# A change to a kernel

A Trainium2 kernel in raw Bass. Each change is traced through the code before it is run; then its result is given, and at the end why.

## The inputs

From the reference program:

~~~python
kernel_name = 'mk_adj_ffn_d2_adj_r2_04e87b'
~~~

The reference program's inputs, by name, type and shape:

~~~text
x: float32 [8, 1024, 128]
adj: int32 [8, 1024, 1024]
L0_gnn_W: float32 [128, 128]
L0_gnn_a: float32 [256, 1]
L0_ffn_gamma: float32 [128]
L0_ffn_beta: float32 [128]
L0_ffn_Wr: float32 [128, 8]
L0_ffn_br: float32 [8]
L0_ffn_W1: float32 [8, 128, 256]
L0_ffn_b1: float32 [8, 256]
L0_ffn_W2: float32 [8, 256, 128]
L0_ffn_b2: float32 [8, 128]
L1_gnn_W: float32 [128, 128]
L1_gnn_a: float32 [32]
L1_ffn_Wr: float32 [128, 8]
L1_ffn_br: float32 [8]
L1_ffn_ln_g: float32 [8, 128]
L1_ffn_ln_b: float32 [8, 128]
L1_ffn_W1: float32 [8, 128, 512]
L1_ffn_b1: float32 [8, 512]
L1_ffn_W2: float32 [8, 512, 128]
L1_ffn_b2: float32 [8, 128]
~~~

## The kernel

This version passes the check below. Parts that the changes do not touch are left out, as marked.

~~~python
import concourse.bass as bass
from concourse import mybir
from contextlib import ExitStack
P = 128
B, N, D = 8, 1024, 128
NT = N // P
HALF = N // 2
EPS = 1e-5
FP32, FP32R, BF16 = mybir.dt.float32, mybir.dt.float32r, mybir.dt.bfloat16
FP8, I32, U32 = mybir.dt.float8e4, mybir.dt.int32, mybir.dt.uint32
ALU = mybir.AluOpType
ACT = mybir.ActivationFunctionType
AX = mybir.AxisListType
def wait(eng, s, v):
    if not isinstance(v, int) or v > 0:
        eng.wait_ge(s, v)
# ... lines 17 to 41 left out
E = 8
# ... lines 43 to 47 left out
def router(nc, sb, sem, K, L, px, Wr, br, W1, b1, W2, b2, gamma, beta, RB, ex=None, padt=None, G=None):
# ... lines 49 to 54 left out
    S = lambda n: sem(f"r{L}_{n}")
# ... lines 56 to 94 left out
    upper, ones = T("upper", [P, P], BF16), T("ones", [P, P], BF16)
# ... lines 96 to 142 left out
    def pool_setup(pool):
# ... lines 144 to 149 left out
        pool.memset(ones[:, :], 1.0).then_inc(s_c, 1)
# ... lines 151 to 216 left out
    def dve_choose(dve, c):
# ... lines 218 to 231 left out
        for k in range(2):
            v, q = (lg, lg2)[k], r0 + 1 + 5 * k
            dve.reduce_max(top[:, k, :], v[:, :, :], AX.X).then_inc(s_r, 1)
# ... lines 235 to 239 left out
            dve.tensor_reduce(low[:, k, :], cand[:, k, :, :], AX.X, ALU.min).then_inc(s_r, 1)
# ... lines 241 to 250 left out
    def dve_place(dve, c):
# ... lines 252 to 271 left out
        dve.tensor_reduce(posf[:, :, :], pk[:, :, :, :], AX.X, ALU.add).then_inc(s_r, 1)
        dve.wait_ge(s_r, c * NR + 12)
        dve.tensor_copy(pos[:, v, :, :], posf[:, :, :]).then_inc(s_pos, 1)
    def dve_table(dve):
# ... lines 276 to 284 left out
        dve.reduce_sum(nbk[:, :], over[:, :, :], AX.X).then_inc(s_t, 1)
# ... lines 286 to 288 left out
        dve.reduce_sum(cbi[:, :], cum[:, :, :], AX.X).then_inc(s_t, 1)
# ... lines 290 to 295 left out
        dve.reduce_sum(tb[:, 0:2, :], G[:, :, :, :], AX.X).then_inc(s_t, 1)
# ... lines 297 to 330 left out
    def pe_prefix(pe, c):
        pe.wait_ge(s_oh, 2 * c + 2)
        pe.matmul(px[1][:, 0:(NT + 1) * E], upper[:, :], ohb[:, :, :], start=True, stop=False)
        for t in range(NT):
            ins = pe.matmul(px[1][:, (t + 1) * E:(NT + 1) * E], ones[:, :], ohb[:, t, :].unsqueeze(1).to_broadcast([P, NT - t, E]), start=False, stop=(t == NT - 1))
# ... lines 336 to 367 left out
def phase_route(nc, sb, pb, sem, K, L, Wr, br, W1, b1, W2, b2, gamma, beta):
    px = [pb(f"r{L}_px{i}", [P, 512], FP32) for i in range(2)]
    R = router(nc, sb, sem, K, L, px, Wr, br, W1, b1, W2, b2, gamma, beta, 3)
# ... lines 371 to 421 left out
def phase_blocks(nc, sb, pb, sem, K, L, Wr, br, W1, b1, W2, b2, gamma, beta):
# ... lines 423 to 430 left out
    S = lambda n: sem(f"f{L}_{n}")
# ... lines 432 to 446 left out
    s_X = [S(f"X{i}") for i in range(XB)]
# ... lines 448 to 517 left out
                xb = x_sb[:, b * NT:(b + 1) * NT, :]
                dve.tensor_tensor(xb, xb, yb[:, b % 2, :, 0, :], ALU.add).then_inc(s_add, 1)
                dve.wait_ge(s_add, 2 * b + 1)
                dve.tensor_tensor(xb, xb, yb[:, b % 2, :, 1, :], ALU.add).then_inc(s_add, 1)
        @block.tensor
        def _(pe):
            def transpose_block(i):
                pe.wait_ge(s_X[i % XB], 16 * (i // XB + 1))
                wait(pe, s_XT, 2 * (i - 1))
                for r in range(4):
                    ins = pe.transpose(xps[i % 2][:, r * P:(r + 1) * P], Xb[:, i % XB, r, 0:D], ident[:, :])
                ins.then_inc(s_xp, 1)
            def hidden(m):
                i, k = m // HB, m % HB
                t, sl = i % TR, slice(k * P, (k + 1) * P)
                if k == 0:
                    pe.wait_ge(s_wl, i + 1)
                    pe.wait_ge(s_XTl, i + 1)
                wait(pe, s_g, m - 3)
                pe.matmul(hps[m % 4][:, :], w1h[:, t, sl], XTh[:, t, :], start=True, stop=False)
                pe.matmul(hps[m % 4][:, :], w1h[:, t, sl], XTl[:, t, :], start=False, stop=False)
                pe.matmul(hps[m % 4][:, :], w1l[:, t, sl], XTh[:, t, :], start=False, stop=True).then_inc(s_h, 1)
            def outputs(m):
                i, k = m // HB, m % HB
                pe.wait_ge(s_g, m + 1)
                if k == 0:
                    wait(pe, s_yt, i - 1)
                for r in range(4):
                    ins = pe.matmul(ops[i % 2][:, r, :], g[:, m % GS, r * P:(r + 1) * P], w2[:, i % WB, k, :], start=(k == 0 and r == 0), stop=(k == HB - 1 and r == 3))
                ins.then_inc(s_y, 1)
            for i in range(AHEAD):
                transpose_block(i)
            for m in range(NM + SKEW):
                if m < NM:
                    hidden(m)
                    if m % HB == 0 and m // HB + AHEAD < NB:
                        transpose_block(m // HB + AHEAD)
                if m >= SKEW:
                    outputs(m - SKEW)
        @block.scalar
        def _(act):
            def split_x(i):
                act.wait_ge(s_xp, i + 1)
                act.wait_ge(s_W[i % WB], 48 * (i // WB + 1))
                scale, bias = ex[:, i % WB, HB:HB + 1], ex[:, i % WB, HB + 1:HB + 2]
                wait(act, s_h, (i - TR + 1) * HB)
                act.activation(XTh[:, i % TR, :], xps[i % 2][:, :], ACT.Identity, scale=scale, bias=bias).then_inc(s_XT, 1)
                wait(act, s_XTl, i - 1)
                act.activation(XTf[:, i % 2, :], xps[i % 2][:, :], ACT.Identity, scale=scale, bias=bias).then_inc(s_XT, 1)
            def split_w(i):
                act.wait_ge(s_W[i % WB], 48 * (i // WB + 1))
                wait(act, s_h, (i - TR + 1) * HB)
                act.activation(w1h[:, i % TR, :], w1[:, i % WB, :], ACT.Copy).then_inc(s_wh, 1)
            for i in range(AHEAD):
                split_w(i)
                split_x(i)
            for m in range(NM):
                i, k = m // HB, m % HB
                act.wait_ge(s_h, m + 1)
                wait(act, s_y, m - GS + 1)
                act.activation(g[:, m % GS, :], hps[m % 4][:, :], ACT.Gelu, bias=ex[:, i % WB, k:k + 1]).then_inc(s_g, 1)
                if k == 0 and i + AHEAD < NB:
                    split_x(i + AHEAD)
                if k == HB // 2 and i + AHEAD < NB:
                    split_w(i + AHEAD)
def phase_gat0(nc, sb, pb, sem, K, x_dram, adj, W, a, layer):
    x_sb, mask_dram = K["x"], K["mask_dram"]
    raw = sb("raw", [P, NT, N], I32)
    clip = sb("clip", [P, NT, N], BF16)
    mask0 = sb("mask0", [P, 2, NT, N], FP8)
    mask1 = sb("mask1", [P, 2, NT, HALF], FP8)
    xl = sb("xl", [P, NT, D], FP32)
    xT = sb("xT", [P, N], FP32)
    V = sb("V", [P, 2, NT, D + 1], FP32)
    Pt = sb("Pt", [P, 2, NT, HALF], FP32)
    u = sb("u", [P, 2, N], FP32)
    stats = sb("stats", [P, NT, 6], FP32)
    mv = sb("mv", [P, NT, 2], FP32)
    rstd = sb("rstd", [P, NT, 1], FP32)
    powc = sb("powc", [P, NT, 1], FP32)
# ... lines 598 to 603 stand in the diff
    WT = sb("WT", [P, D], FP32)
    a2 = sb("a2", [P, 2], FP32)
    Wsrc = sb("Wsrc", [P, P], FP32)
    hsum = sb("hsum", [P, 2, D], FP32)
    lone = sb("lone", [P, NT], FP32)
    den = sb("den", [P, NT], FP32)
    rden = sb("rden", [P, NT], FP32)
    lr = sb("lr", [P, 2, NT], FP32)
    att = sb("att", [P, 2, NT, D], FP32)
    neg = sb("neg", [P, NT, D], FP32)
    ident, identb = K["ident"], K["identb"]
    ones = sb("ones", [P, P], FP32)
    adjT = [pb(f"adjT{i}", [P, NT, P], BF16) for i in range(2)]
    sbc = [pb(f"sbc{i}", [P, HALF], FP32) for i in range(2)]
    misc = pb("misc", [P, 512], FP32)
    HG = [(0, 3), (3, 3), (6, 2)]
    out = [pb(f"attout{i}", [P, 512], FP32) for i in range(3)]
    CE = D + 2
    scratch = raw[:, :, :].rearrange("p t j -> p (t j)").bitcast(FP32)
    R = router(nc, sb, sem, K, 0, sbc, *layer, RB=2,
               ex=att[:, :, :, :].rearrange("p s t d -> p (s t d)")[:, 0:E * EXW].rearrange("p (e w) -> p e w", w=EXW),
               padt=scratch[:, 0:4 * RW].rearrange("p (r w) -> p r w", w=RW),
               G=scratch[:, N:N + 2 * NB * (E - 1)].rearrange("p (k n e) -> p k n e", k=2, e=E - 1))
    s_x0, s_xr, s_w = sem("g0_x0"), sem("g0_xr"), sem("g0_w")
    s_raw = [sem(f"g0_raw{i}") for i in range(NT)]
    s_clip = sem("g0_clip")
    s_adjT = [sem(f"g0_adjT{i}") for i in range(2)]
    s_mask = sem("g0_mask")
    s_mst = [sem(f"g0_mst{i}") for i in range(2)]
    s_stat, s_m, s_var, s_rstd, s_xl = sem("g0_stat"), sem("g0_m"), sem("g0_var"), sem("g0_rstd"), sem("g0_xl")
    s_xp, s_xT = sem("g0_xp"), sem("g0_xT")
# ... lines 635 to 641 stand in the diff
    s_setup, s_wt, s_dv = sem("g0_setup"), sem("g0_wt"), sem("g0_dv")
    x_v = x_dram.rearrange("b (t p) d -> p (b t) d", p=P)
    adj_v = adj.rearrange("b (t p) j -> b t p j", p=P)
    with nc.Block() as block:
        @block.sync
        def _(sp):
            def load(c):
                for t in range(NT):
                    wait(sp, s_clip, (c - 1) * NT + t + 1)
                    sp.dma_start(raw[:, t, :], adj_v[bass.ds(c, 1), t, :, :].rearrange("o p j -> (o p) j")).then_inc(s_raw[t], 16)
            sp.dma_start(x_sb[:, 0:NT, :], x_v[:, 0:NT, :]).then_inc(s_x0, 16)
            sp.dma_start(Wext[:, 0:D], W).then_inc(s_w, 16)
            sp.dma_start(a2[:, 0:1], a[0:D, :]).then_inc(s_w, 16)
            sp.dma_start(a2[:, 1:2], a[D:2 * D, :]).then_inc(s_w, 16)
            load(0)
            sp.dma_start(x_sb[:, NT:B * NT, :], x_v[:, NT:B * NT, :]).then_inc(s_xr, 16)
            R.sp_setup(sp)
            def step(b):
                if b < B - 2:
                    load(b + 2)
                if b == -1:
                    R.sp_params(sp)
                for hf in range(2):
                    sp.wait_ge(s_mask, (b + 1) * NT + 4 * (hf + 1))
                    sp.dma_start(mask_dram[bass.ds(b + 1, 1), :, :, hf * (HALF // 4):(hf + 1) * (HALF // 4)].rearrange("o p j i -> (o p) j i"),
                                 mask1[:, hf, :, :].bitcast(I32)).then_inc(s_mst[hf], 16)
            for b in range(-1, B - 1):
                step(b)
            for hf in range(2):
                sp.wait_ge(s_mst[hf], B * 16)
            R.sp_pads(sp)
        @block.gpsimd
        def _(pool):
            pool.memset(powc[:, :, :], -0.5).then_inc(s_setup, 1)
            pool.memset(ones[:, :], 1.0).then_inc(s_setup, 1)
            pool.memset(V[:, :, :, D:D + 1], 1.0).then_inc(s_setup, 1)
            pool.wait_ge(s_setup, 3)
            def deviation(c):
                pool.wait_ge(s_var, c + 1)
                pool.tensor_tensor(rstd[:, :, :], mv[:, :, 1:2], powc[:, :, :], ALU.pow).then_inc(s_rstd, 1)
            def step(b, r, q, done, work, prepare):
                if b == -1:
                    deviation(0)
                    R.pool_setup(pool)
                if q >= 0:
                    R.pool_gate(pool, q)
                if 0 <= r < B:
                    R.pool_roots(pool, r)
                if prepare and b < B - 2:
                    deviation(b + 2)
                if q >= 0:
                    for t in range(NT):
                        if work:
                            pool.wait_ge(s_out, b * NT + t + 1)
                        R.pool_scatter(pool, q, 0, t, t + 1)
                        R.pool_scatter(pool, q, 1, t, t + 1)
            route_pipeline(step)
        @block.vector
        def _(dve):
            dve.wait_ge(s_w, 48)
            dve.wait_ge(s_wt, 1)
            dve.tensor_copy(WT[:, :], misc[:, 0:P]).then_inc(s_dv, 1)
            dve.wait_ge(s_wt, 2)
            dve.tensor_copy(Wext[:, D:D + 2], out[0][:, 0:2]).then_inc(s_dv, 1)
            dve.tensor_copy(Wsrc[:, :], out[0][:, 0:1].to_broadcast([P, P])).then_inc(s_dv, 1)
            dve.wait_ge(s_x0, 16)
            def weights(b, s, hf):
                hold(dve, (s_F, b + 1), (s_mask, b * NT + 4 * (hf + 1)), (s_out, (b - 1) * NT + 4 * (hf + 1)))
                for j in range(NT):
                    ins = dve.scalar_tensor_tensor(Pt[:, hf, j, :], u[:, s, hf * HALF:(hf + 1) * HALF], F[:, s, j:j + 1],
                                                   mask0[:, s, j, hf * HALF:(hf + 1) * HALF], ALU.max, ALU.mult)
                ins.then_inc(s_Pt[hf], 1)
            def moments(c):
                xt = lambda t: x_sb[:, bass.ds(c * NT + t, 1), :].rearrange("p o d -> p (o d)")
                for t in range(NT):
                    ins = dve.bn_stats(stats[:, t, :], xt(t))
                ins.then_inc(s_stat, 1)
                hold(dve, (s_stat, c + 1))
                for t in range(NT):
                    ins = dve.bn_aggr(mv[:, t, :], stats[:, t, :])
                ins.then_inc(s_m, 1)
                dve.wait_ge(s_m, c + 1)
                dve.tensor_scalar(mv[:, :, 1:2], mv[:, :, 1:2], EPS, None, ALU.add).then_inc(s_var, 1)
            def normalise(c):
                xt = lambda t: x_sb[:, bass.ds(c * NT + t, 1), :].rearrange("p o d -> p (o d)")
                dve.wait_ge(s_rstd, c + 1)
                wait(dve, s_xp, c * 2)
                for t in range(NT):
                    ins = dve.tensor_scalar(xl[:, t, :], xt(t), mv[:, t, 0:1], rstd[:, t, :], ALU.subtract, ALU.mult)
                    if t % 4 == 3:
                        ins.then_inc(s_xl, 1)
            def clip_adj(c, hf):
                for t in range(4 * hf, 4 * hf + 4):
                    dve.wait_ge(s_raw[t], (c + 1) * 16)
                    wait(dve, s_adjT[t % 2], (c - 1) * 4 + t // 2 + 1)
                    dve.tensor_scalar(clip[:, t, :], raw[:, t, :], 1.0, -1.0, ALU.min, ALU.max).then_inc(s_clip, 1)
            def largest(c):
                dve.wait_ge(s_V, c * 3 + 3)
# ... lines 740 to 745 stand in the diff
                dve.wait_ge(s_dM, c + 1)
                dve.tensor_scalar(ndmax[:, :], dmax[:, 1:2], -1.0, None, ALU.mult).then_inc(s_nd, 1)
            def finish(b, s, g):
                t0, n = HG[g]
                d = out[g][:, 0:n * (D + 1)].rearrange("p (t c) -> p t c", c=D + 1)[:, :, D]
                dve.wait_ge(s_out, b * NT + t0 + n)
                dve.tensor_scalar(lone[:, t0:t0 + n], d, 0.0, None, ALU.is_equal).then_inc(s_den, 1)
                dve.wait_ge(s_den, b * 6 + 2 * g + 1)
                dve.scalar_tensor_tensor(den[:, t0:t0 + n], lone[:, t0:t0 + n], float(N), d, ALU.mult, ALU.add).then_inc(s_den, 1)
                dve.wait_ge(s_den, b * 6 + 2 * g + 2)
                dve.reciprocal(rden[:, t0:t0 + n], den[:, t0:t0 + n]).then_inc(s_rd, 1)
                dve.wait_ge(s_rd, b * 6 + 2 * g + 1)
                dve.tensor_tensor(lr[:, s, t0:t0 + n], lone[:, t0:t0 + n], rden[:, t0:t0 + n], ALU.mult).then_inc(s_rd, 1)
            def update(b, s):
                dve.wait_ge(s_rd, b * 6 + 6)
                dve.wait_ge(s_hsum, b + 1)
                for t in range(NT):
                    dve.wait_ge(s_att, b * NT + t + 1)
                    ins = dve.scalar_tensor_tensor(att[:, s, t, :], hsum[:, s, :], lr[:, s, t:t + 1], att[:, s, t, :], ALU.mult, ALU.add)
                ins.then_inc(s_full, 1)
                dve.wait_ge(s_full, b + 1)
                dve.tensor_scalar(neg[:, :, :], att[:, s, :, :], 0.0, None, ALU.min).then_inc(s_neg, 1)
                xb = x_sb[:, bass.ds(b * NT, NT), :].rearrange("p t d -> p (t d)")
                dve.scalar_tensor_tensor(xb, att[:, s, :, :].rearrange("p t d -> p (t d)"), 0.0, xb, ALU.max, ALU.add).then_inc(s_up, 1)
            def update_negative(b):
                xb = x_sb[:, bass.ds(b * NT, NT), :].rearrange("p t d -> p (t d)")
                dve.wait_ge(s_e, b + 1)
                dve.wait_ge(s_up, b * 2 + 1)
                dve.scalar_tensor_tensor(xb, neg[:, :, :].rearrange("p t d -> p (t d)"), -1.0, xb, ALU.add, ALU.add).then_inc(s_up, 1)
            def step(b, r, q, done, work, prepare):
                s = b % 2
                if b == -1:
                    moments(0)
                    normalise(0)
                    clip_adj(0, 0)
                    clip_adj(0, 1)
                if b == 0:
                    R.dve_setup(dve)
                if 0 <= r < B:
                    dve.wait_ge(s_up, 2 * r + 2)
                    R.dve_statistics(dve, r)
                if 0 <= b < B - 2:
                    moments(b + 2)
                if done:
                    finish(b - 1, 1 - s, 2)
                if prepare and b >= 0:
                    clip_adj(b + 1, 1)
                if 0 <= r < B:
                    R.dve_shift(dve, r)
                if q >= 0:
                    R.dve_place(dve, q)
                if work:
                    weights(b, s, 1)
                if done:
                    update(b - 1, 1 - s)
                if 0 <= b < B - 2:
                    normalise(b + 2)
                if prepare:
                    largest(b + 1)
                if work:
                    finish(b, s, 0)
                if prepare:
                    collect_largest(b + 1)
                if done:
                    update_negative(b - 1)
                if b == 1:
                    R.dve_biases(dve)
                if 0 <= r < B:
                    R.dve_choose(dve, r)
                if work:
                    finish(b, s, 1)
                if b == -1:
                    dve.wait_ge(s_xr, 16)
                    moments(1)
                    normalise(1)
                if 0 <= b < B - 2:
                    clip_adj(b + 2, 0)
                if prepare:
                    weights(b + 1, 1 - s, 0)
                if b == -1:
                    clip_adj(1, 0)
            route_pipeline(step)
            R.dve_table(dve)
        @block.tensor
        def _(pe):
            pe.wait_ge(s_w, 48)
            pe.transpose(misc[:, 0:P], Wext[:, 0:D], ident[:, :]).then_inc(s_wt, 1)
            pe.wait_ge(s_dv, 1)
            pe.matmul(out[0][:, 0:2], WT[:, :], a2[:, :], start=True, stop=True).then_inc(s_wt, 1)
            pe.wait_ge(s_dv, 3)
            pe.wait_ge(s_setup, 3)
            def attend(b, s, t):
                pe.wait_ge(s_Pt[t // 4], b + 1)
                g = t // 3
                wait(pe, s_att, (b - 1) * NT + sum(HG[g]))
                c0 = (t - HG[g][0]) * (D + 1)
                for j in range(NT):
                    ins = pe.matmul(out[g][:, c0:c0 + D + 1], Pt[:, t // 4, j, (t % 4) * P:(t % 4 + 1) * P], V[:, s, j, :],
                                    start=(j == 0), stop=(j == NT - 1))
                ins.then_inc(s_out, 1)
            def transpose_adj(c, t):
                pe.wait_ge(s_clip, c * NT + t + 1)
                wait(pe, s_mask, c * NT + t - 1)
                for j in range(NT):
                    ins = pe.transpose(adjT[t % 2][:, j, :], clip[:, t, j * P:(j + 1) * P], identb[:, :])
                ins.then_inc(s_adjT[t % 2], 1)
            def project(c, f, part):
                if part < 2:
                    g = part
                    if g == 0:
                        wait(pe, s_hsum, c)
                        wait(pe, s_dM, c)
                    pe.wait_ge(s_xl, c * 2 + g + 1)
                    wait(pe, s_xT, c * 2 + g)
                    for t in range(4):
                        ins = pe.transpose(misc[:, t * P:(t + 1) * P], xl[:, g * 4 + t, :], ident[:, :])
                    ins.then_inc(s_xp, 1)
                elif part < 5:
                    g = part - 2
                    t0, n = HG[g]
                    pe.wait_ge(s_xT, c * 2 + 2)
                    wait(pe, s_V, c * 3 + g)
                    for t in range(n):
                        ins = pe.matmul(misc[:, t * CE:(t + 1) * CE], xT[:, (t0 + t) * P:(t0 + t + 1) * P], Wext[:, :], start=True, stop=True)
                    ins.then_inc(s_hp, 1)
                elif part == 5:
                    wait(pe, s_u, c * 3)
                    if c == 2:
                        pe.wait_ge(R.s_br, 1)
                    if c >= 3:
                        pe.wait_ge(R.s_lgr, c - 2)
# ... lines 877 to 886 stand in the diff
            def step(b, r, q, done, work, prepare):
                s = b % 2
                for t in range(NT):
                    if t == 0 and q >= 0:
                        wait(pe, s_u, 3 * min(b, B - 1) + 2)
                        R.pe_prefix(pe, q)
                    if t == 2 and b == 1:
                        pe.wait_ge(s_u, 3 * b + 2)
                        R.pe_setup(pe)
                    if t == 3 and 0 <= r < B:
# ... lines 897 to 914 stand in the diff
        @block.scalar
        def _(act):
            def masks(c, f, t):
                hf = t // 4
                if t % 4 == 0:
                    wait(act, s_mst[hf], c * 16)
                    wait(act, s_Pt[hf], c - 1)
                hold(act, (s_adjT[t % 2], c * 4 + t // 2 + 1))
                act.activation(mask0[:, f, :, t * P:(t + 1) * P], adjT[t % 2][:, :, :], ACT.Relu, saturate=False)
                act.activation(mask1[:, hf, :, (t % 4) * P:(t % 4 + 1) * P], adjT[t % 2][:, :, :], ACT.Square, saturate=False).then_inc(s_mask, 1)
            def evacuate_xT(c, g):
                act.wait_ge(s_xp, c * 2 + g + 1)
                wait(act, s_sbc, c * 2)
                act.activation(xT[:, g * 512:(g + 1) * 512], misc[:, :], ACT.Copy).then_inc(s_xT, 1)
            def values(c, f, g):
                t0, n = HG[g]
                act.wait_ge(s_hp, c * 3 + g + 1)
                hv = misc[:, 0:n * CE].rearrange("p (t c) -> p t c", c=CE)
                act.activation(V[:, f, t0:t0 + n, 0:D], hv[:, :, 0:D], ACT.Copy)
                act.activation(dcol[:, t0:t0 + n], hv[:, :, D + 1], ACT.Copy).then_inc(s_V, 1)
            def total(c, f):
                act.wait_ge(s_hs, c + 1)
                wait(act, s_full, c - 1)
                act.activation(hsum[:, f, :], misc[:, 0:D], ACT.Copy).then_inc(s_hsum, 1)
            def factors(c, f):
                act.wait_ge(s_dM, c + 1)
                wait(act, s_Pt[1], c - 1)
                for hf in range(2):
                    act.wait_ge(s_sbc, c * 2 + hf + 1)
                    act.activation(u[:, f, hf * HALF:(hf + 1) * HALF], sbc[hf][:, :], ACT.Relu, bias=dmax[:, 1:2]).then_inc(s_u, 1)
                act.wait_ge(s_u, c * 3 + 2)
                act.activation(u[:, f, :], u[:, f, :], ACT.Exp, scale=-1.0).then_inc(s_u, 1)
                act.wait_ge(s_nd, c + 1)
                act.wait_ge(s_u, c * 3 + 3)
                act.activation(F[:, f, :], dcol[:, :], ACT.Exp, bias=ndmax[:, :]).then_inc(s_F, 1)
            def scale(b, s, g):
                t0, n = HG[g]
                act.wait_ge(s_rd, b * 6 + 2 * g + 1)
                if g == 0:
                    wait(act, s_up, b * 2 - 1)
                    if b == 0:
                        act.wait_ge(R.s_exd, 16)
                for t in range(t0, t0 + n):
                    c0 = (t - t0) * (D + 1)
                    act.activation(att[:, s, t, :], out[g][:, c0:c0 + D], ACT.Copy, scale=rden[:, t:t + 1]).then_inc(s_att, 1)
            def step(b, r, q, done, work, prepare):
                s = b % 2
                for t in range(NT):
                    if t == 0 and q >= 0:
                        R.act_prefix(act, q)
                    if prepare:
                        if t < 2:
                            evacuate_xT(b + 1, t)
                        elif t < 5:
                            values(b + 1, 1 - s, t - 2)
                        masks(b + 1, 1 - s, t)
                    if t == 0 and done:
                        scale(b - 1, 1 - s, 1)
                    if t == 1 and done:
                        scale(b - 1, 1 - s, 2)
                    if t == 2 and 0 <= r < B:
                        act.wait_ge(R.s_k, 2)
                        R.act_normalise(act, r)
                    if t == 4 and 0 <= r < B:
                        R.act_evacuate(act, r, 0)
                        R.act_evacuate(act, r, 1)
                        R.act_copy(act, r)
                    if t == 4 and done:
                        act.wait_ge(s_neg, b)
                        act.activation(neg[:, :, :], neg[:, :, :], ACT.Exp).then_inc(s_e, 1)
                    if t == 5 and 0 <= r < B:
                        R.act_logits(act, r)
                    if t == 6 and prepare:
# ... lines 988 to 995 stand in the diff
    C = HD + 1
    ONE = 0x38383838
    STEEP = 1e20
    BY_DVE = (3, 2) * (NH // 2)
    x_sb, ident = K["x"], K["ident"]
    mask_dram = K["mask_dram"]
    S = lambda n: sem(f"g1_{n}")
    T = lambda n, s, d: sb(f"g1_{n}", s, d)
    mask = T("mask", [P, 2, NT, N], FP8)
    near = T("near", [P, 4, NT, N], FP8)
    s_row = T("s_row", [P, 4, N], FP32)
    e1T = T("e1T", [NH, N], FP32)
    rows_dram = K["rows_dram"]
    xl = T("xl", [P, NT, D], FP32)
    xT = T("xT", [P, 2, N], FP32)
    stats = T("stats", [P, NT, 6], FP32)
    mv = T("mv", [P, NT, 2], FP32)
    rstd = T("rstd", [P, NT], FP32)
    powc = T("powc", [P, NT], FP32)
    Wext = T("Wext", [P, D + 2 * NH], FP32)
    ab = T("ab", [P, 2 * HD], FP32)
    wtmp = T("wtmp", [P, 2, D], FP32)
    hV = T("hV", [P, NT, D + 2 * NH], FP32)
    nd = T("nd", [P, 2, NT, NH], FP32)
    steep = T("steep", [P, 2, NT, NH], FP32)
    dpm = T("dpm", [P, NH], FP32)
    dmax = T("dmax", [P, NH], FP32)
    zz = T("zz", [P, 4, NT, NH], FP32)
    FF = T("FF", [P, 2, NT, NH], FP32)
    EE = T("EE", [P, 2, 2, NT, NH], FP32)
    g32 = T("g32", [P, NT, NH, 2 * C], FP32)
    rem = T("rem", [P, NT, NH, 2 * C], FP32)
    G = T("G", [P, 2, NT, NH, 3, 2 * C], BF16)
    Af = T("Af", [P, 2, NT, NH, C], FP32)
    Bf = T("Bf", [P, 2, NT, NH, 2 * C], FP32)
    t1 = T("t1", [P, NT, NH, C], FP32)
    t2 = T("t2", [P, NT, NH, C], FP32)
    rden = T("rden", [P, NT, NH, 1], FP32)
    onx = T("onx", [P, NT, NH, HD], FP32)
    misc = pb("g1_misc", [P, 512], FP32)
    e1_ps = [pb(f"g1_e1_ps{i}", [NH, 512], FP32) for i in range(2)]
    ap = pb("g1_ap", [P, 512], FP32)
    bp = [pb(f"g1_bp{i}", [P, 2, 512], FP32) for i in range(2)]
    HG = [(0, 3), (3, 3), (6, 2)]
    CE = D + 2 * NH
    s_c, s_w, s_ws, s_mask = S("c"), S("w"), S("ws"), S("mask")
    s_st, s_m, s_var, s_rstd, s_xl, s_xp, s_xT, s_hp, s_hV = (S(n) for n in "st m var rstd xl xp xT hp hV".split())
    s_dpm, s_dM, s_nd, s_zf, s_zd, s_z, s_F, s_E = (S(n) for n in "dpm dM nd zf zd z F E".split())
    s_gv, s_g32, s_hi, s_rem, s_mid, s_G = (S(n) for n in "gv g32 hi rem mid G".split())
    s_row_ready = [S(f"row{i}") for i in range(4)]
    s_e1p, s_e1, s_e1st, s_cmp, s_cmpA, s_near, s_bp, s_Bf, s_ap, s_Af = (S(n) for n in "e1p e1 e1st cmp cmpA near bp Bf ap Af".split())
    s_prod, s_sum, s_rden, s_on, s_x = (S(n) for n in "prod sum rden on x".split())
    E1, EVAC_E1 = 1, 5
    STATS, NORM, TRANSPOSE, EVAC_XT, PROJECT, EVAC_H, MAXIMUM, EXPONENTS, FACTORS, SCALED, HIGH, MIDDLE = \
        0, 4, (6, 8), (11, 13), (0, 2, 4), (3, 5, 7), 7, 8, 9, 9, 13, 15
    def combine(eng, b, s):
        eng.wait_ge(s_Bf, (b + 1) * 2 * NH)
        eng.wait_ge(s_Af, (b + 1) * NT)
        eng.wait_ge(s_E, (b + 1) * 2)
        if isinstance(b, int):
            eng.wait_ge(s_on, b)
        eb = lambda k: EE[:, s, k, :, :].unsqueeze(3).to_broadcast([P, NT, NH, C])
        eng.tensor_tensor(t1[:, :, :, :], Bf[:, s, :, :, 0:C], eb(0), ALU.mult).then_inc(s_prod, 1)
        eng.tensor_tensor(t2[:, :, :, :], Af[:, s, :, :, :], Bf[:, s, :, :, C:2 * C], ALU.subtract).then_inc(s_prod, 1)
        eng.wait_ge(s_prod, b * 3 + 2)
        eng.tensor_tensor(t2[:, :, :, :], t2[:, :, :, :], eb(1), ALU.mult).then_inc(s_prod, 1)
        eng.wait_ge(s_prod, b * 3 + 3)
        eng.tensor_tensor(t1[:, :, :, :], t1[:, :, :, :], t2[:, :, :, :], ALU.add).then_inc(s_sum, 1)
    def add(eng, b):
        eng.wait_ge(s_rden, b + 1)
        if isinstance(b, int):
            eng.wait_ge(s_x, b)
        eng.tensor_tensor(onx[:, :, :, :], t1[:, :, :, 0:HD], rden[:, :, :, :].to_broadcast([P, NT, NH, HD]), ALU.mult).then_inc(s_on, 1)
        eng.wait_ge(s_on, b + 1)
        xb = x_sb[:, bass.ds(b * NT, NT), :].rearrange("p t d -> p (t d)")
        eng.tensor_tensor(xb, xb, onx[:, :, :, :].rearrange("p t h d -> p (t h d)"), ALU.add).then_inc(s_x, 1)
    def ends(b):
        return isinstance(b, int) and b == B
    def more(b):
        return not (isinstance(b, int) and b >= B - 2)
    with nc.Block() as block:
        @block.sync
        def _(sp):
# ... lines 1079 to 1087 left out
            def step(b, s, done, work, prepare):
# ... lines 1089 to 1091 left out
                if prepare:
# ... lines 1093 to 1100 left out
                if prepare:
# ... lines 1102 to 1105 left out
        def _(pool):
# ... lines 1107 to 1111 left out
            def largest(c):
                hold(pool, (s_dpm, c + 1))
                pool.partition_all_reduce(dmax[:, :], dpm[:, :], P, K["rmax"]).then_inc(s_dM, 1)
# ... lines 1115 to 1122 left out
            def step(b, s, done, work, prepare):
# ... lines 1124 to 1131 left out
                if prepare:
                    largest(b + 1)
                if prepare:
# ... lines 1135 to 1137 left out
        def _(dve):
# ... lines 1139 to 1143 left out
            for k in range(2):
                dve.reduce_sum(Wext[:, D + k * NH:D + (k + 1) * NH], wtmp[:, k, :].rearrange("p (h d) -> p h d", d=HD), AX.X).then_inc(s_ws, 1)
# ... lines 1146 to 1164 left out
            def prepare_at(c, f, n):
                e1, e2 = hV[:, :, D:D + NH], hV[:, :, D + NH:CE]
                if n in EVAC_H:
# ... lines 1168 to 1170 left out
                    dve.tensor_copy(hV[:, t0:t0 + k, :], misc[:, 0:k * CE].rearrange("p (t c) -> p t c", c=CE)).then_inc(s_hV, 1)
                if n == MAXIMUM:
                    dve.wait_ge(s_hV, c * 3 + 3)
                    dve.reduce_max(dpm[:, :], e2.rearrange("p t h -> p h t"), AX.X).then_inc(s_dpm, 1)
                    dve.tensor_scalar(nd[:, f, :, :], e2, -1.0, None, ALU.mult).then_inc(s_nd, 1)
                    dve.tensor_scalar(steep[:, f, :, :], e2, STEEP, None, ALU.mult).then_inc(s_nd, 1)
                if n == EXPONENTS:
                    dve.wait_ge(s_dM, c + 1)
# ... lines 1179 to 1214 left out
            def sum_parts(b, s, h):
                k = b * NH + h
                dve.wait_ge(s_bp, k + 1)
                for g in range(2):
                    dve.reduce_sum(Bf[:, s, 4 * g:4 * g + 4, h, :], bp[h % 2][:, g, 0:4 * 6 * C].rearrange("p (t s c) -> p t c s", s=3, c=2 * C), AX.X).then_inc(s_Bf, 1)
                dve.wait_ge(s_ap, k + 1)
                dve.reduce_sum(Af[:, s, h, :, :], ap[:, 0:NH * 3 * C].rearrange("p (h s c) -> p h c s", s=3, c=C), AX.X).then_inc(s_Af, 1)
            def step(b, s, done, work, prepare):
# ... lines 1223 to 1225 left out
                for h in range(NH):
                    if work:
                        compare(b, s, h)
                    if prepare:
# ... lines 1230 to 1243 left out
                    if prepare:
# ... lines 1245 to 1250 left out
        def _(pe):
            pe.wait_ge(s_ws, 4)
            def transpose_at(c, n):
                if n in TRANSPOSE:
# ... lines 1255 to 1259 left out
                    for t in range(4):
                        ins = pe.transpose(misc[:, t * P:(t + 1) * P], xl[:, g * 4 + t, :], ident[:, :])
                    ins.then_inc(s_xp, 1)
            def prepare_at(c, f, n):
# ... lines 1264 to 1268 left out
                if n in PROJECT:
# ... lines 1270 to 1274 left out
                    for t in range(k):
                        ins = pe.matmul(misc[:, t * CE:(t + 1) * CE], xT[:, f, (t0 + t) * P:(t0 + t + 1) * P], Wext[:, :], start=True, stop=True)
                    ins.then_inc(s_hp, 1)
            def step(b, s, done, work, prepare):
# ... lines 1279 to 1281 left out
                for h in range(NH):
# ... lines 1283 to 1292 left out
                    if prepare:
# ... lines 1294 to 1301 left out
                    if prepare:
# ... lines 1303 to 1305 left out
        def _(act):
# ... lines 1307 to 1315 left out
            def evacuate_at(c, f, n):
                if n in EVAC_XT:
# ... lines 1318 to 1320 left out
                    act.activation(xT[:, f, g * 512:(g + 1) * 512], misc[:, :], ACT.Copy).then_inc(s_xT, 1)
# ... lines 1322 to 1346 left out
            def step(b, s, done, work, prepare):
# ... lines 1348 to 1350 left out
                for h in range(NH):
                    if work:
                        compare(b, s, h)
                    if prepare:
# ... lines 1355 to 1358 left out
def build(nc, A, out, stop=9):
    outer = ExitStack()
    with outer:
        sem = lambda n: outer.enter_context(nc.semaphore(n))
# ... lines 1363 to 1372 left out
        s_c = sem("consts")
# ... lines 1374 to 1384 left out
        def phase(f, *args):
            with ExitStack() as ctx:
                sb = lambda n, s, d: ctx.enter_context(nc.sbuf_tensor(n, s, d))
                pb = lambda n, s, d: ctx.enter_context(nc.psum_tensor(n, s, d))
# ... lines 1389 to 1416 left out
~~~

## The check

Each version is built for the chip and then run in the instruction-level simulator with its race detector on. The run must end, and the outputs must be finite and agree with the reference within bounds. A version can fail by a data race, a semaphore race, a deadlock, NaN or inf, wrong values, a read of memory that it has not written, or a refusal by the build. The simulator fills memory that was never written with NaN and refuses most reads of bytes that still belong to an earlier tile.

## Change 1, to the kernel above

~~~diff
--- before.py
+++ after.py
@@ -598,6 +598,7 @@
     dcol = sb("dcol", [P, NT], FP32)
     dmax = sb("dmax", [P, 2], FP32)
     diag = sb("diag", [P, P], FP32)
+    vsum = sb("vsum", [P, D], FP32)
     ndmax = sb("ndmax", [P, 1], FP32)
     F = sb("F", [P, 2, NT], FP32)
     Wext = sb("Wext", [P, D + 2], FP32)
@@ -635,7 +636,7 @@
     s_hp, s_V = sem("g0_hp"), sem("g0_V")
     s_sbc, s_u, s_F = sem("g0_sbc"), sem("g0_u"), sem("g0_F")
     s_dm, s_dg, s_mx, s_dM, s_nd = sem("g0_dm"), sem("g0_dg"), sem("g0_mx"), sem("g0_dM"), sem("g0_nd")
-    s_hs, s_hsum = sem("g0_hs"), sem("g0_hsum")
+    s_vs, s_hs, s_hsum = sem("g0_vs"), sem("g0_hs"), sem("g0_hsum")
     s_Pt = [sem(f"g0_Pt{i}") for i in range(2)]
     s_out, s_den, s_rd, s_att, s_full = sem("g0_out"), sem("g0_den"), sem("g0_rd"), sem("g0_att"), sem("g0_full")
     s_neg, s_e, s_up = sem("g0_neg"), sem("g0_e"), sem("g0_up")
@@ -740,6 +741,8 @@
                 dve.reduce_max(dmax[:, 0:1], dcol[:, :], AX.X).then_inc(s_dm, 1)
                 dve.wait_ge(s_dm, c + 1)
                 dve.tensor_scalar(diag[:, :], ident[:, :], dmax[:, 0:1], None, ALU.mult).then_inc(s_dg, 1)
+                wait(dve, s_hs, c)
+                dve.reduce_sum(vsum[:, :], V[:, c % 2, :, 0:D].rearrange("p t d -> p d t"), AX.X).then_inc(s_vs, 1)
             def collect_largest(c):
                 dve.wait_ge(s_mx, c + 1)
                 dve.reduce_max(dmax[:, 1:2], misc[:, 2 * P:3 * P], AX.X).then_inc(s_dM, 1)
@@ -877,10 +880,9 @@
                     for hf in range(2):
                         pe.matmul(sbc[hf][:, :], Wsrc[:, :], xT[:, hf * HALF:(hf + 1) * HALF], start=True, stop=True).then_inc(s_sbc, 1)
                 else:
-                    pe.wait_ge(s_V, c * 3 + 3)
-                    for j in range(NT):
-                        ins = pe.matmul(misc[:, 0:D], ones[:, :], V[:, f, j, 0:D], start=(j == 0), stop=(j == NT - 1))
-                    ins.then_inc(s_hs, 1)
+                    pe.wait_ge(s_vs, c + 1)
+                    pe.wait_ge(s_dM, c + 1)
+                    pe.matmul(misc[:, 0:D], ones[:, :], vsum[:, :], start=True, stop=True).then_inc(s_hs, 1)
             def maximum(c):
                 pe.wait_ge(s_dg, c + 1)
                 pe.matmul(misc[:, 2 * P:3 * P], ones[:, :], diag[:, :], start=True, stop=True).then_inc(s_mx, 1)
@@ -897,18 +899,17 @@
                         pe.wait_ge(s_u, 3 * min(b, B - 1) + 2)
                         R.pe_transpose(pe, r, 0)
                         R.pe_transpose(pe, r, 1)
+                    if prepare and t == 5:
+                        maximum(b + 1)
                     if t == 5 and 0 <= r < B:
                         R.pe_logits(pe, r)
                     if prepare:
                         if t < 5:
                             project(b + 1, 1 - s, t)
-                        elif t == 5:
-                            project(b + 1, 1 - s, 6)
                         elif t == 6:
                             project(b + 1, 1 - s, 5)
+                            project(b + 1, 1 - s, 6)
                         transpose_adj(b + 1, t)
-                    if prepare and t == 5:
-                        maximum(b + 1)
                     if work:
                         attend(b, s, t)
             route_pipeline(step)
@@ -988,8 +989,8 @@
                         factors(b + 1, 1 - s)
                     if t == 6 and work:
                         scale(b, s, 0)
-                if prepare:
-                    total(b + 1, 1 - s)
+                    if t == 6 and prepare:
+                        total(b + 1, 1 - s)
             route_pipeline(step)
 def phase_gat1(nc, sb, pb, sem, K, W, a):
     NH, HD, ALPHA = 8, D // 8, 0.2
~~~

### Trace

1. The hunks, in order.
- Hunk 1 adds the SBUF tensor `vsum`, [128, 128] fp32, 512 bytes per partition.
- Hunk 2 adds the semaphore `s_vs`.
- Hunk 3 adds to `largest(c)` a wait on `s_hs` ≥ c and a `reduce_sum` of `V[:, c % 2, :, 0:D]` into `vsum`, incrementing `s_vs`.
- Hunk 4 replaces the 8 matmuls of `project` part 6 by one matmul on `vsum` into `misc[:, 0:D]`. The wait on `s_V` goes and waits on `s_vs` and `s_dM` come in.
- Hunk 5 moves `maximum` ahead of `R.pe_logits` at t == 5, and moves part 6 from t == 5 to t == 6, after part 5.
- Hunk 6 moves `total` on ScalarE from after the t loop into t == 6, after `factors` and `scale(b, s, 0)`.

2. Space and legality. The growth is 512 bytes and one semaphore. The router's allocations are left out, so no total can be formed. The new reduce reads an SBUF view [128, 128, 8] with steps 1 and 129 elements and reduces the innermost axis, the same form as `e2.rearrange("p t h -> p h t")`. The matmul takes SBUF fp32 operands and writes 128 fp32 columns, inside one bank.

3. The slot. `project` and `values` are called with c = b + 1 and f = 1 − b % 2. For b = −1, Python gives s = 1, so f = 0 and c = 0. For b = 0, f = 1 and c = 1. For b = 3, f = 0 and c = 4. For b = 6, f = 1 and c = 7. In each case `c % 2` equals f.

4. The read of V by VectorE. `largest` opens with `dve.wait_ge(s_V, c * 3 + 3)`: 3 for c = 0, 6 for c = 1, 24 for c = 7. `s_V` is carried by the `dcol` activation, and the activation that writes V, just before it, carries nothing. Is V then complete? The old TensorE sum read V behind this same count, so no ordering stronger than this increment existed for V before; the reader changes engine, and the edge from ScalarE stays identical. Column D is not read by the reduce.

5. The overwrite of V. `values(c + 2)` rewrites the slot after `act.wait_ge(s_hp, ...)`. Has the reduce of c finished? Part 6 of c waits `s_vs` ≥ c + 1 at t == 6 of step c − 1, and the matmuls that raise `s_hp` for c + 2 are issued in step c + 1, behind that wait. The chain holds for c = 0 (`s_vs` ≥ 1) through c = 5 (`s_vs` ≥ 6).

6. `vsum`. Its first write is the reduce for c = 0, where `wait` is skipped because c = 0, and the first read waits `s_vs` ≥ 1. The write for c waits `s_hs` ≥ c, raised on completion of the matmul that read `vsum` for c − 1. Each semaphore gets one increment per c from one engine, and the two alternate strictly, so each wait value has one possible source.

7. The removed wait `s_V` ≥ 3c + 3 also kept TensorE from writing `misc` while `values(c, f, 2)` read it. The new wait on `s_vs` follows VectorE's wait on that count, so it is implied. `maximum(c)` waits `s_dg` ≥ c + 1, raised in `largest` behind the same wait, so its earlier position loses nothing.

8. The bank `misc`, all engines. The Trainium skill, "PSUM — Partial Sum Buffer", states that two engines on one bank and quadrant collide even on disjoint columns. The accesses for one c, from `maximum` to part 0 of c + 1:
- `maximum` writes columns 256:384 and raises `s_mx`.
- `collect_largest` reads them after `s_mx` ≥ c + 1 and raises `s_dM`.
- Part 6 writes columns 0:128 after `s_dM` ≥ c + 1 and raises `s_hs`.
- `total` reads 0:128 after `s_hs` ≥ c + 1 and raises `s_hsum`.
- Part 0 of c + 1 transposes in after `wait(pe, s_hsum, c)` and `wait(pe, s_dM, c)`, evaluated at c + 1.
Each access waits on the completion of the one before. The line `pe.wait_ge(s_dM, c + 1)` is what separates the VectorE read from the moved TensorE write.

9. Written-bits. The new matmul has `start=True, stop=True`, so it overwrites. It clears bits over the bank and leaves data, and columns 256:384 were already consumed. No group is open in `misc` at that point.

10. Deadlock on TensorE's new waits. At t == 6 of step b, TensorE waits for `largest(b + 1)` and `collect_largest(b + 1)`. What does VectorE need before those?
- `largest` needs `s_V`, from ScalarE at t == 4, and `s_hs` ≥ b + 1, from the previous step's t == 6.
- `finish(b, s, 0)` needs `s_out` ≥ 8b + 3, from `attend` at t == 2.
- `collect_largest` needs `s_mx`, from t == 5.
- `update(b − 1)` needs `s_hsum` ≥ b, from two steps earlier, and `s_att` from `scale` at ScalarE t ≤ 1.
- `normalise(b + 2)` needs `s_xp` ≥ 2b + 4, from TensorE t == 1.
All printed sources lie before t == 6. Between t == 5 and the wait stand `R.pe_logits`, `transpose_adj(b + 1, 5)`, `attend(b, s, 5)` and part 5. `attend` at t == 5 needs `s_Pt[1]` from `weights(b, s, 1)`, ahead of `largest`. Part 5 waits `R.s_lgr` ≥ c − 2; that increment is left out, and the wait keeps its place, ahead of the new waits.

11. `maximum` now precedes `R.pe_logits`. It needs `s_dg`. Formerly it stood after `pe_logits` in the same t, so the question is whether VectorE needs the logits before `largest`. `R.dve_choose` stands after `collect_largest`, and `R.dve_place(q)` concerns an earlier batch. The router's waits are left out.

12. Deadlock on ScalarE. At t == 6 the order is `masks(b + 1, 1 − s, 6)`, `factors`, `scale`, `total`. `masks` at t == 6 needs `transpose_adj(b + 1, 6)`, which now follows part 6; part 6 needs the items of step 10, none from ScalarE t == 6. `total` needs `s_hs` ≥ b + 2, raised already before that transpose, and `s_full` ≥ b from `update(b − 1)`, which precedes `largest`. `transpose_adj(b + 1, 6)` needs `s_mask` from t == 4. `R.act_logits` at t == 5 needs `pe_logits`, now behind `s_dg`, which needs only ScalarE t == 4. For b = −1: `largest(0)` and `collect_largest(0)` follow the clips, and `s_full` has no wait. No cycle forms.

13. `hsum`. `total(c, f)` overwrites slot f after `wait(act, s_full, c - 1)`, the end of `update(c − 2)`; the reader waits `s_hsum` ≥ b + 1. Both lines are unchanged, and the counts are one per c.

14. Values. The old result summed V over 8 tiles and 128 partitions in PSUM. The new one sums over t in fp32, then over partitions with `ones`. The sum is the same up to rounding order.

15. Forecast. Every new access has a completion wait ahead of it, no wait cycle appears in the printed lines, and the arithmetic is equivalent. The riskiest new access is the moved write into `misc[:, 0:D]` against VectorE's read of the same bank, closed by `pe.wait_ge(s_dM, c + 1)`. The remaining exposure is SBUF space and the router's omitted waits. The version is expected to pass.

Verdict before the run: it passes the check (chance of passing: 86 in 100).

### Result

The version passed the check. It also gave the right result on a Trainium2 chip.

## Why change 1 passed

A near version failed with a data race:

~~~text
PsumBankConflict: PSUM bank conflict (core 0): PE WRITE(misc) and the earlier DVE READ(misc) both use PSUM bank 4, partitions 0-31, and nothing orders them: the earlier instruction is DVE instruction #40 and engine PE is only synchronized with DVE instructions through #39.
Prior Instruction I-1245 : DVE TensorReduce wait:S[g0_mx]>=1 out=[dt.float32@dmax_set+1:[[2, 128], [1, 1]]] in=[dt.float32@misc_set+256:[[512, 128], [1, 128]]] op=AluOpType.max axis=AxisListType.X  update:S[g0_dM]++1
[cut]
~~~

From that version to this one:

~~~diff
--- before.py
+++ after.py
@@ -882,4 +882,5 @@
                 else:
                     pe.wait_ge(s_vs, c + 1)
+                    pe.wait_ge(s_dM, c + 1)
                     pe.matmul(misc[:, 0:D], ones[:, :], vsum[:, :], start=True, stop=True).then_inc(s_hs, 1)
             def maximum(c):
~~~

The easiest place to break was the PSUM tensor `misc`. The change moves part 6 of `project` behind `maximum`, so its matmul into `misc[:, 0:D]` now comes while `collect_largest` may be reading `misc[:, 2 * P:3 * P]`. The columns, 0:128 and 256:384, are disjoint but lie in one 2 KiB bank. The rule comes from the Trainium skill, "PSUM — Partial Sum Buffer": two engines on one bank and quadrant collide whatever their columns, and colliding reads return wrong data.

`pe.wait_ge(s_dM, c + 1)` closes this, since that `reduce_max` carries the `s_dM` increment. `s_vs` cannot: it is raised in `largest`, ahead of `collect_largest`.

The near version lacks that line. Its message names the earlier access, I-1245, the reduce waiting `g0_mx>=1` (c = 0) and reading `misc` at offset 256, with PE synchronized only through DVE #39, short of #40. The PE write is cut from the message; it is part 6's matmul: its waits are the only difference between the versions, and the next printed TensorE write to `misc`, part 0 of c = 1, already waits `s_dM` ≥ 1. The near version on a chip: not run.

Before the change, part 6 was issued ahead of `maximum`, and matmuls complete in program order ("TensorE: Matmul & The Clock Gate"), so `s_mx` covered it.

The trace in hindsight. The forecast was right. Step 8 decided it, naming `pe.wait_ge(s_dM, c + 1)` as the line between the VectorE read and the moved write.

Step 8 is right in "`wait(pe, s_hsum, c)` … evaluated at c + 1": `project` runs there with c + 1, so the value is c + 1, met by `total(c)`; the reading stands.

Step 10 is right in "`s_hsum` ≥ b, from two steps earlier": `total(b − 1)` runs in step b − 2, which is two steps earlier, so this also stands.

Steps 2, 10, 11 and 12 rested on left-out router lines; step 4 leaned on the old kernel's wait. The pass settles space and the router's waits.

To carry over. When a matmul is moved later in TensorE's order, list every VectorE and ScalarE access to the same PSUM bank, on disjoint columns too, and find a wait, direct or through another engine, that covers that access itself. A wait on an earlier instruction of the same engine does not cover it.
